# A change to a kernel

A Trainium2 kernel in Tile for eight cores. Each change is traced through the code before it is run; then its result is given, and at the end why.

## The inputs

From the reference program:

~~~python
kernel_name = 'mk_conv_preact_d4_conv_nchw32_r4_824ed0'
~~~

The reference program's inputs, by name, type and shape, before any split over the cores:

~~~text
x: bfloat16 [16, 32, 64, 64]
L0_conv_weights_r: bfloat16 [4, 32, 32, 8, 16]
L0_conv_weights_i: bfloat16 [4, 32, 32, 8, 16]
L1_conv_gain: bfloat16 [1, 6]
L2_conv_weight: bfloat16 [32, 32, 5, 5]
L3_conv_weights: bfloat16 [32, 32, 64, 64]
~~~

## The kernel

This version passes the check below.

~~~python
import numpy as np
import ml_dtypes
from concourse import mybir
from concourse.libnrt import PhysicalAddress, get_dma_mask_from_physical, logical_to_physical_core_id
BF = mybir.dt.bfloat16
FP = mybir.dt.float32
ALU = mybir.AluOpType
ACT = mybir.ActivationFunctionType
AX = mybir.AxisListType
GROUPS = [list(range(8))]
ALL = ("core_a", "core_b", "hbm")
def input_shard_spec():
    return {
        "x": (ALL, None, None, None),
        "L0_conv_weights_r": (None, None, None, None, ALL),
        "L0_conv_weights_i": (None, None, None, None, ALL),
        "L3_conv_weights": (ALL, None, None, None),
    }
def make_consts():
    C, F = {}, {}
    n = np.arange(64)
    th = 2*np.pi*np.outer(n, n)/64
    cos, sin = np.cos(th), np.sin(th)
    e2 = np.eye(2)
    kxs = list(range(14)) + list(range(50, 64))
    def fwd(halves, extra, order, dc):
        blk = {"r": cos, "-r": -cos, "i": -sin, "-i": sin}
        cols = []
        for a in range(2):
            for k in zip(*halves):
                for kk in k:
                    cols += [blk[order[a][0]][kk], blk[order[a][1]][kk]]
        if extra is not None:
            for a in range(2):
                cols += [blk[order[a][0]][extra], blk[order[a][1]][extra]]
        m = np.array(cols).T
        w = m.shape[1] + (2 if dc else 0)
        out = np.zeros((2, 64, 2, w))
        for p in range(2):
            out[p, :, p, :m.shape[1]] = m
            if dc:
                out[p, :, p, -1] = 0.5
                out[1-p, :, p, -1] = -0.5
        return out.reshape(128, 2*w)
    xo = (("i", "r"), ("-r", "i"))
    C["f0"] = fwd((kxs[:14], kxs[14:]), None, xo, True)
    bd = lambda m: np.kron(e2, m)
    il = lambda m: np.kron(m, e2)
    ib = lambda m: np.einsum("ij,bc->ibcj", m, e2).reshape(2*m.shape[0], 2*m.shape[1])
    c16, s16 = cos[:16].T.copy(), sin[:16].T.copy()
    c16z = c16.copy(); c16z[:, 0] = 0
    C["c0"], C["s0"], C["c0z"] = bd(c16), bd(s16), bd(c16z)
    o16 = np.zeros((64, 16)); o16[:, 0] = 1
    C["on0"] = bd(o16)
    C["avg"] = np.full((128, 128), 1/8192)
    C["ident"] = np.eye(128)
    al = np.full((16, 1), 2.0); al[0] = 1
    es = lambda r, i: np.concatenate([il(r), il(i)], 1)
    C["e0"] = np.concatenate([es(al*cos[:16], al*sin[:16]), es(-al*sin[:16], al*cos[:16])], 0)
    def fin(cr, ci):
        K = cr.shape[0]
        out = np.zeros((2, 2, 2, 2, K, 2, 64))
        for gb in range(2):
            for p in range(2):
                out[0, gb, gb, p, :, p] = cr
                out[1, gb, gb, p, :, p] = ci
        return np.concatenate(list(out.reshape(4, 4*K, 128)), 1)
    C["g0"] = fin(cos[kxs]/4096, -sin[kxs]/4096)
    q = np.arange(8)
    F8 = [np.ones(8)/np.sqrt(8)]
    fr = [0]
    for k in (1, 2, 3):
        F8 += [np.cos(2*np.pi*k*q/8)/2, np.sin(2*np.pi*k*q/8)/2]
        fr += [k, k]
    F8 += [np.cos(np.pi*q)/np.sqrt(8)]
    fr = np.array(fr + [4])
    B8 = np.kron(np.eye(8), np.array(F8).T)
    C["b1"] = bd(B8)
    C["b2"] = il(B8)
    C["b3"] = il(B8.T)
    hp = lambda m: np.einsum("ij,pq->pijq", m, e2).reshape(128, 128)
    C["b4"] = hp(B8.T)
    C["idp"] = hp(np.eye(64))
    sm = np.zeros((64, 64)); df = np.zeros((64, 64))
    for o in range(64):
        for d, a, b in ((-1, 1, -1), (0, 2, 0), (1, 1, 1)):
            if 0 <= o+d < 64:
                sm[o+d, o] += a
                df[o+d, o] += b
    C["sob"] = np.tile(np.concatenate([sm, df], 1)/32, (2, 1))
    C["dw"], C["sw"] = il(df), il(sm)
    C["pavg"] = il(np.kron(np.eye(8), np.ones((8, 8)))/64)
    C["bones"] = il(np.ones((64, 64))/64)
    C["wtm"] = np.repeat(np.kron(np.eye(8), np.ones((8, 1))), 2, 0)
    pad = np.zeros((64, 68))
    for j, s in enumerate([1] + list(range(64)) + [62, 61, 2]):
        pad[s, j] = 1
    C["pad"] = il(pad)
    C["on2"] = il(np.ones((64, 1)))
    half = (range(16), range(16, 32))
    C["fk"] = fwd(half, 32, xo, False)
    C["k1"] = bd(cos)
    C["k2"] = bd(sin)
    C["f3"] = fwd(half, 32, xo, True)
    c64z = cos.copy(); c64z[:, 0] = 0
    o64 = np.zeros((64, 64)); o64[:, 0] = 1
    C["c3"], C["s3"], C["c3z"], C["c3n"], C["on3"] = ib(cos), ib(sin), ib(c64z), ib(-cos), ib(o64)
    rb = lambda m: m.reshape(8, 8, 2, 256).transpose(0, 2, 1, 3).reshape(128, 256)
    C["e3r"] = rb(es(cos, sin))
    C["e3i"] = rb(es(-sin, cos))
    cr = 2*cos[:32].copy(); cr[0] = 1
    ci = -2*sin[:32]; ci[0] = cos[32]
    g3 = np.zeros((2, 4, 4, 32, 4, 16))
    for o in range(4):
        for i, m in enumerate((cr/4096, ci/4096)):
            g3[i, :, o, :, o] = m.reshape(32, 16, 4).transpose(2, 0, 1)
    C["g3"] = np.concatenate(list(g3.reshape(8, 128, 64)), 1)
    c = np.arange(128) % 32
    F["q"] = (c[:, None]//2 == c[None]//2)/8192.0
    P, NB = 8, 6
    ky = np.arange(P, dtype=np.float32); ky = np.minimum(ky, P-ky)
    kx = np.arange(P//2+1, dtype=np.float32)
    r = np.sqrt(ky[:, None]**2 + kx[None]**2)
    r = np.clip(r/np.float32(np.sqrt(2.0*(P//2)**2)+1e-08), 0, 1).astype(np.float32)
    cen = np.linspace(0, 1, NB).astype(np.float32)
    w = np.maximum(1 - np.abs(r[None]-cen[:, None, None])/np.float32(1/(NB-1)), 0)
    w = w/(w.sum(0, keepdims=True)+1e-8)
    hf = (r >= 0.6).astype(np.float32)
    wk = w[:, fr][:, :, fr]
    hk = hf[fr][:, fr]
    F["mw"] = np.repeat(np.tile(np.transpose(wk, (2, 0, 1)), (8, 1, 1)), 2, 0).reshape(128, 48)
    F["hf"] = np.repeat(np.tile(0.5*hk.T, (8, 1)), 2, 0)
    F["gm"] = (np.arange(128)[:, None] % 32 // 2 == np.arange(16)[None]) * 1.0
    C["ones"] = np.ones((128, 1))
    F["sg"] = np.where(np.arange(128) // 32 % 2 == 0, -1.0, 1.0)[:, None]
    F["bm"] = np.tile(np.eye(2), (64, 1))
    F["avf"] = np.full((128, 128), 1/8192)
    C["b2n"] = -np.sqrt(8)*C["b2"]
    F["sob1"] = np.tile(-C["sob"].sum(0, keepdims=True), (128, 1))
    F["bmb"] = np.kron(np.eye(2), np.ones((64, 1)))
    return C, F
FIRST = ("f0", "avg", "c0", "s0", "c0z", "on0", "fk", "ones")
SECOND = ("ident", "e0", "g0")
def kernel(tc, ins, outs):
    nc = tc.nc
    x, out = ins["x"], outs[0]
    C, F = make_consts()
    V, S, T, G = nc.vector, nc.scalar, nc.tensor, nc.gpsimd
    with tc.sbuf_pool(name="sb", bufs=1) as sb, \
         tc.psum_pool(name="ps", bufs=5) as pp, \
         tc.psum_pool(name="pk", bufs=3) as pk, \
         tc.manual_schedule(engines={mybir.EngineType.PE, mybir.EngineType.Activation, mybir.EngineType.DVE}):
        mm, tp = T.matmul, T.transpose
        def ps():
            return pp.tile([128, 512], FP, name="ps", tag="ps")
        def psb():
            return pp.tile([128, 1024], BF, name="ps", tag="ps")
        def psk():
            return pk.tile([128, 512], FP, name="pk", tag="pk")
        turn = [0]
        def evac(o, i):
            turn[0] += 1
            if turn[0] % 2:
                V.tensor_copy(o, i)
            else:
                S.copy(o, i)
        x0 = sb.tile([128, 16, 2, 64], BF, name="x0")
        xv = x.rearrange("b (g p) h w -> (p h) g b w", p=2)
        def load_x():
            for g in (0, 8):
                for b in range(2):
                    nc.sync.dma_start(out=x0[:, g:g + 8, b], in_=xv[:, g:g + 8, b])
        K = {}
        def load_consts(names, tag, eng):
            mats = []
            for n in names:
                m = np.zeros((128, C[n].shape[1]), np.float32)
                m[:C[n].shape[0]] = C[n]
                mats.append(m)
            arr = np.concatenate(mats, 1).astype(ml_dtypes.bfloat16)
            d = nc.inline_tensor(arr, name="cst_" + tag)
            t = sb.tile([128, arr.shape[1]], BF, name="cs_" + tag)
            ld = eng.dma_start(out=t[:], in_=d[:, :])
            o = 0
            for n in names:
                K[n] = t[:, o:o + C[n].shape[1]]
                o += C[n].shape[1]
            return ld
        load_consts(FIRST, "a", nc.scalar)
        load_x()
        fp = np.concatenate([F["q"], F["mw"], F["hf"], F["gm"], F["sg"], F["bm"], F["avf"], -F["sg"], F["sob1"], F["bmb"]], 1).astype(np.float32)
        fd = nc.inline_tensor(fp, name="cst_f")
        ft = sb.tile([128, fp.shape[1]], FP, name="cs_f")
        nc.sync.dma_start(out=ft[:], in_=fd[:, :])
        Q, MW, HF, GM, SG = ft[:, 0:128], ft[:, 128:176], ft[:, 176:184], ft[:, 184:200], ft[:, 200:201]
        SOB1 = ft[:, 332:460]
        BMB = ft[:, 460:462]
        BM, AVF, SG2 = ft[:, 201:203], ft[:, 203:331], ft[:, 331:332]
        W0 = sb.tile([128, 2, 2, 32, 16], BF, name="W0")
        for hf in range(2):
            bs = slice(0, 4, 3) if hf == 0 else slice(1, 3)
            wr = ins["L0_conv_weights_r"][bs].rearrange("b i o x y -> i b (o x y)")
            wi = ins["L0_conv_weights_i"][bs].rearrange("b i o x y -> i b (o x y)")
            for row, ver, w in ((0, 0, wi), (0, 1, wr), (1, 0, wr), (1, 1, wi)):
                lo = hf * 64 + row * 32
                nc.sync.dma_start(out=W0[lo:lo + 32, :, ver].rearrange("i b o z -> i b (o z)"), in_=w)
        Wk = sb.tile([128, 32, 2, 64], BF, name="Wk")
        wv = ins["L3_conv_weights"].rearrange("(a b) c h w -> a h b c w", a=2)
        def load_k(c, n):
            return [nc.sync.dma_start(out=Wk[64 * a:64 * a + 64, c:c + n, b], in_=wv[a][:, b, c:c + n])
                    for a in range(2) for b in range(2)]
        load_k(0, 8)
        load_k(8, 12)
        T0 = sb.tile([128, 32, 2, 14], BF, name="T0")
        G.memset(T0[64:128].rearrange("p o a k -> p (o a k)"), 0.0)
        V2 = sb.tile([128, 32, 8, 5], BF, name="V2")
        G.memset(V2[:], 0.0)
        gn = sb.tile([128, 6], BF, name="gn")
        nc.sync.dma_start(out=gn[:], in_=ins["L1_conv_gain"][0:1, :].to_broadcast([128, 6]))
        def late(loads, after):
            for i in loads:
                tc.add_manual_dep(i.ins, after.ins.name,
                                  mybir.DependencyInfo(mybir.DependencyClass.Sync, mybir.DependencyReason.DATA),
                                  reason="leave the DMA queues to the exchange before it")
        def loads_2():
            cw = ins["L2_conv_weight"].rearrange("o c u v -> c o (u v)")
            return [load_consts(tuple(n for n in C if n not in FIRST + SECOND), "c", nc.sync)] + [
                nc.sync.dma_start(out=V2[32 * hr:32 * hr + 32, :, hr:hr + 5, :].rearrange("c o u v -> c o (u v)"), in_=cw)
                for hr in range(4)]
        wu = sb.tile([128, 512], BF, name="wu")
        V.memset(wu[:], 0.0)
        wq = sb.tile([128, 1], FP, name="wq")
        S.activation(wq[:], wu[:, 0:1], ACT.Sqrt)
        pid = nc.partition_id()
        def busy(n, pool=None):
            p = (pool or psk)()
            for _ in range(n):
                mm(p[:], lhsT=wu[:, 0:128], rhs=wu[:], start=True, stop=True)
        W0c = sb.tile([128, 14, 2, 2, 32], BF, name="W0c")
        KB = [sb.tile([128, 8, 8, 2, 2, 8, 4], BF, name=f"KB{i}", tag=f"big{i}") for i in range(2)]
        KN = sb.tile([128, 8, 2, 2, 8, 4], BF, name="KN")
        G.memset(KN[:], 0.0)
        V.memset(KB[0][0:64, :, :, 1].rearrange("p k w v r m -> p (k w) (v r m)"), 0.0)
        V.memset(KB[1][0:64, 0:4, :, 1].rearrange("p k w v r m -> p (k w) (v r m)"), 0.0)
        G.memset(KB[1][0:64, 4:8, :, 1].rearrange("p k w v r m -> p (k w) (v r m)"), 0.0)
        for i in range(2):
            G.memset(KB[i][64:128, :, :, 0].rearrange("p k w v r m -> p (k w) (v r m)"), 0.0)
        def relay0():
            for bd, lo, n in ((0, 0, 6), (1, 6, 8)):
                o = W0c[:, lo:lo + n].rearrange("p k y v o -> p v o k y")
                i = W0[:, bd, :, :, 0:2 * n].rearrange("p v o (k y) -> p v o k y", y=2)
                V.tensor_scalar(o[:, 0], i[:, 0], SG, None, ALU.mult)
                last = V.tensor_copy(o[:, 1], i[:, 1])
            return last
        Ks = sb.tile([128, 8, 17, 8, 4], BF, name="Ks")
        G.memset(Ks[64:128, :, 16].rearrange("p s w o -> p s (w o)"), 0.0)
        X3 = [sb.tile([128, 8, 2, 9 - i, 8], BF, name=f"X3{i}") for i in range(2)]
        G.memset(X3[0][64:128, :, :, 8], 0.0)
        kturn, kpool = [0], [psk]
        def kevac(o, i, eng):
            kturn[0] += 1
            if eng == "V" or (eng is None and kturn[0] % 2):
                V.tensor_copy(o, i)
            else:
                S.copy(o, i)
        YK = sb.tile([128, 2, 132, 32], BF, name="YK", tag="k17")
        def kgen():
            for c in range(32):
                p = psk()
                mm(p[:, 0:264], lhsT=Wk[:, c].rearrange("p a w -> p (a w)"), rhs=K["fk"], start=True, stop=True)
                yield [(YK[:, :, :, c], p[:, 0:264].rearrange("p (a k) -> p a k", a=2))]
            for kp in range(0, 17, 2):
                m, n = (128, 2) if kp < 16 else (64, 1)
                pr = [kpool[kp // 2 % len(kpool)]() for _ in range(2)]
                for j in range(n):
                    for a in range(2):
                        for i in range(2):
                            col = 64 * i + 4 * (kp + j) if kp < 16 else 128 + 2 * i
                            for b in range(2):
                                mm(pr[b][0:m, (2 * j + a) * 64:(2 * j + a) * 64 + 64],
                                   lhsT=YK[64 * b:64 * b + 64, a, col:col + m // 32].rearrange("p k c -> p (k c)"),
                                   rhs=K[("k1", "k2")[i]][64 * b:64 * b + 64, 64 * b:64 * b + 64], start=i == 0, stop=i == 1)
                yield [(Ks[0:m, :, kp + j, :, b::2].rearrange("p s k a -> p a s k"),
                        pr[b][0:m, 128 * j:128 * j + 128].rearrange("p (a s k) -> p a s k", a=2, s=8))
                       for b in range(2) for j in range(n)] if n == 1 else [
                       (Ks[0:m, :, kp:kp + n, :, b::2].rearrange("p s n k a -> p n a s k"),
                        pr[b][0:m, 0:128 * n].rearrange("p (n a s k) -> p n a s k", a=2, s=8, n=n)) for b in range(2)]
        kit = kgen()
        kwait = []
        def kmm(n):
            for _ in range(n):
                o = next(kit, None)
                if o is not None:
                    kwait.append(o)
        def kev(n, eng=None):
            for _ in range(n):
                if kwait:
                    for o, i in kwait.pop(0):
                        kevac(o, i, eng)
        def ksteps(n, eng=None):
            for _ in range(n):
                kmm(1)
                kev(1, eng)
        def a2a(dst, src):
            with tc.collective(replica_groups=GROUPS, shared_outs=[dst[:]], sems=1) as cc:
                (recv,) = cc.sems
                cc.remote_dma_broadcast_einops(dst[:], src[:], remote_sem=recv, rearrange="R p S f -> S p R f")
                cc.wait_inc(recv, 16, acquire=[dst[:]])
        def a2a2(dst, src):
            with tc.collective(replica_groups=GROUPS, shared_outs=[d[:] for d in dst], sems=2) as cc:
                for i in range(2):
                    cc.remote_dma_broadcast_einops(dst[i][:], src[i], remote_sem=cc.sems[i], rearrange="R p S f -> S p R f")
                for i in range(2):
                    cc.wait_inc(cc.sems[i], 16, acquire=[dst[i][:]])
        def rstd(name, mean, e2, n, meanwhile=None, eps=1e-5):
            v = sb.tile([128, n], FP, name=name + "_v")
            V.tensor_tensor(v[:], mean, mean, ALU.mult)
            V.scalar_tensor_tensor(v[:], e2, eps, v[:], ALU.add, ALU.subtract)
            r = sb.tile([128, n], FP, name=name + "_r")
            S.activation(r[:], v[:], ACT.Sqrt)
            if meanwhile:
                meanwhile()
            ready[name] = V.reciprocal(r[:], r[:])
            return r
        bw = lambda t: t.rearrange("p g (b w) -> p g b w", b=2)
        out_r, ready = {}, {}
        def rstd_c(name, ms):
            t = sb.tile([128, 4, 16], FP, name=name + "_t")
            V.tensor_tensor(t[:].rearrange("p (k b) g -> p k b g", k=2), ms[:].rearrange("p (k g b) -> p k b g", g=16, b=2),
                            GM.unsqueeze(1).unsqueeze(1).to_broadcast([128, 2, 2, 16]), ALU.mult)
            yield
            s = sb.tile([128, 4], FP, name=name + "_sel")
            V.tensor_reduce(s[:], t[:], AX.X, ALU.add)
            yield
            out_r[name] = rstd(name, s[:, 0:2], s[:, 2:4], 2)
        def stats_w(name, xt, sq):
            p = ps()
            for k, t in enumerate((xt, sq)):
                for hb in range(16):
                    mm(p[:, 2 * k:2 * k + 2], lhsT=t[:, 4 * hb:4 * hb + 4].rearrange("p h c -> p (h c)"),
                             rhs=K["on2"], start=hb == 0, stop=hb == 15)
            s = sb.tile([128, 4], FP, name=name + "_s")
            V.tensor_copy(s[:], p[:, 0:4])
            kev(1, "S")
            busy(2, ps)
            p2 = ps()
            mm(p2[:, 0:4], lhsT=Q, rhs=s[:], start=True, stop=True)
            kmm(1)
            busy(2, ps)
            ms = sb.tile([128, 4], FP, name=name + "_ms")
            V.tensor_copy(ms[:], p2[:, 0:4])
            return ms
        def stats1(p, xt, sq, gs):
            for k, t in enumerate((xt, sq)):
                for g in gs:
                    mm(p[:, 16 * k + g:16 * k + g + 1], lhsT=t[:, g], rhs=K["ones"], start=True, stop=True)
        def sums(p, mask, name):
            t = sb.tile([128, 2, 16, 2], FP, name=name)
            V.tensor_tensor(t[:], p[:, 0:32].rearrange("p (k g) -> p k g", k=2).unsqueeze(3).to_broadcast([128, 2, 16, 2]),
                            mask.unsqueeze(1).unsqueeze(1).to_broadcast([128, 2, 16, 2]), ALU.mult)
            return t
        x0f = x0[:].rearrange("p g b w -> p g (b w)")
        busy(7)
        sq0 = sb.tile([128, 16, 128], BF, name="sq0", tag="sq")
        Y0 = sb.tile([128, 114, 32], BF, name="Y0", tag="Y")
        pst = psk()
        def fwd(Y, xt, f, w, gs, eng):
            for g in gs:
                p = ps()
                mm(p[:, 0:2 * w], lhsT=xt[:, g], rhs=f, start=True, stop=True)
                o, i = Y[:, :, 2 * g:2 * g + 2].rearrange("p k c -> p c k"), p[:, 0:2 * w].rearrange("p (c k) -> p c k", c=2)
                if eng[g] == "V":
                    V.tensor_copy(o, i)
                else:
                    S.copy(o, i)
        e0 = "SSSSVSVSVSVSVSVS"
        def sq_0(h):
            V.tensor_tensor(sq0[:, h:h + 8], x0f[:, h:h + 8], x0f[:, h:h + 8], ALU.mult)
        sq_0(0)
        fwd(Y0, x0f, K["f0"], 114, range(0, 6), e0)
        stats1(pst, x0f, sq0, range(0, 8))
        fwd(Y0, x0f, K["f0"], 114, range(6, 8), e0)
        sq_0(8)
        stats1(pst, x0f, sq0, range(8, 16))
        sm0 = sums(pst, BMB, "sm0")
        fwd(Y0, x0f, K["f0"], 114, range(8, 11), e0)
        p0 = psk()
        mm(p0[:, 0:64], lhsT=AVF, rhs=sm0[:].rearrange("p k g b -> p (k g b)"), start=True, stop=True)
        ms0 = sb.tile([128, 64], FP, name="ms0")
        fwd(Y0, x0f, K["f0"], 114, range(11, 12), e0)
        V.tensor_copy(ms0[:], p0[:, 0:64])
        c0 = rstd_c("n0", ms0)
        for g in range(12, 16):
            fwd(Y0, x0f, K["f0"], 114, (g,), e0)
            if g in (13, 14):
                next(c0)
        for _ in c0:
            pass
        r0 = out_r["n0"]
        late(load_k(20, 12), ready["n0"])
        X0 = sb.tile([128, 8, 2, 14, 2], BF, name="X0")
        p = ps()
        pv = p[:, 0:448].rearrange("p (k b y) -> p k b y", b=2, y=16)
        def lhs(Y, col, n):
            return Y[:, col:col + n].rearrange("p k c -> p (k c)")
        for kp in range(14):
            o = pv[:, kp]
            if kp == 0:
                mm(o[0:64], lhsT=lhs(Y0, 0, 2), rhs=K["c0z"], start=True, stop=False)
                mm(o[0:64], lhsT=lhs(Y0, 112, 2), rhs=K["on0"], start=False, stop=False)
                mm(o[0:64], lhsT=lhs(Y0, 56, 2), rhs=K["s0"], start=False, stop=True)
                mm(o[64:128], lhsT=lhs(Y0, 2, 2), rhs=K["c0"], start=True, stop=False)
                mm(o[64:128], lhsT=lhs(Y0, 58, 2), rhs=K["s0"], start=False, stop=True)
            else:
                mm(o, lhsT=lhs(Y0, 4 * kp, 4), rhs=K["c0"], start=True, stop=False)
                mm(o, lhsT=lhs(Y0, 56 + 4 * kp, 4), rhs=K["s0"], start=False, stop=True)
        for b in range(2):
            x0_out = V.tensor_scalar(X0[:, :, b].rearrange("p s k y -> p k s y"),
                            pv[:, :, b].rearrange("p k (s y) -> p k s y", y=2), r0[:, b:b + 1], None, ALU.mult)
        X0r = sb.tile([128, 8, 56], BF, name="X0r")
        a2a(X0r, X0[:].rearrange("p s b k y -> p s (b k y)"))
        late([load_consts(SECOND, "b", nc.sync)], x0_out)
        relay0()
        ksteps(7, "S")
        xr = X0r[:].rearrange("p r (b k y) -> p (r b) k y", k=14, y=2)
        p = ps()
        pv0 = p[:, 0:448].rearrange("p (k y r) -> p k y r", k=14, y=2)
        w0v = W0c[:].rearrange("p k y v o -> p k y (v o)")
        for kp in range(14):
            for y in range(2):
                for hf in range(2):
                    lo = 64 * hf
                    mm(pv0[lo:lo + 64, kp, y],
                             lhsT=w0v[lo:lo + 64, kp, y],
                             rhs=xr[lo:lo + 64, :, kp, y], start=True, stop=True)
        P0 = sb.tile([128, 8, 2, 2, 14], BF, name="P0")
        for y in range(2):
            evac(P0[:, :, y].rearrange("p s b k -> p k s b"), pv0[:, :, y].rearrange("p k (s b) -> p k s b", b=2))
        D0 = sb.tile([128, 8, 56], BF, name="D0")
        a2a(D0, P0[:].rearrange("p s y b k -> p s (y b k)"))
        ksteps(8)
        d0v = D0[:].rearrange("p r (z k) -> p (r z) k", k=14)
        for n, (k0, k1) in enumerate(((0, 4), (4, 8), (8, 11), (11, 14))):
            p = psb()
            for kp in range(k0, k1):
                tp(p[0:32, (kp - k0) * 128:(kp - k0 + 1) * 128], d0v[:, :, kp], K["ident"])
            pv = p[0:32, 0:128 * (k1 - k0)].rearrange("p (k a r o) -> p r a o k", a=2, r=2, o=32)
            for r in range(2):
                ld = (S.copy if n % 2 else V.tensor_copy)(
                    T0[32 * r:32 * r + 32, :, :, k0:k1].rearrange("p o a k -> p a o k"), pv[:, r])
            if n == 0:
                late(loads_2(), ld)
        ksteps(3, "S")
        Vs = sb.tile([112, 8, 2, 128], BF, name="Vs")
        t0f = T0[:].rearrange("p o a k -> p (o a k)")
        for q0 in range(0, 8, 2):
            p = ps()
            for j in range(2):
                mm(p[0:112, j * 256:(j + 1) * 256], lhsT=t0f[:, 112 * (q0 + j):112 * (q0 + j) + 112], rhs=K["e0"],
                   start=True, stop=True)
            evac(Vs[:, q0:q0 + 2].rearrange("p q r w -> p (q r w)"), p[0:112])
        x1 = sb.tile([128, 16, 128], BF, name="x1")
        x0q = x0[:].rearrange("p (q a) b w -> p a q w b", a=2)
        x1q = x1[:].rearrange("p (q a) (w b) -> p a q w b", a=2, b=2)
        mt = sb.tile([128, 6, 8], FP, name="mt")
        V.tensor_tensor(mt[:], MW.rearrange("p (n k) -> p n k", k=8), gn[:].unsqueeze(2).to_broadcast([128, 6, 8]), ALU.mult)
        m0 = sb.tile([128, 8], FP, name="m0")
        V.tensor_reduce(m0[:], mt[:].rearrange("p n k -> p k n"), AX.X, ALU.add)
        V.tensor_scalar(m0[:], m0[:], 0.0, None, ALU.max)
        m1 = sb.tile([128, 8], FP, name="m1")
        V.tensor_tensor(m1[:], m0[:], HF, ALU.mult)
        pst = ps()
        sq1 = sb.tile([128, 16, 128], BF, name="sq1", tag="sq")
        p1 = []
        for n in range(4):
            gb, qh = divmod(n, 2)
            p = ps()
            for r in range(2):
                mm(p[:], lhsT=K["g0"][0:112, (2 * r + gb) * 128:(2 * r + gb + 1) * 128],
                   rhs=Vs[:, 4 * qh:4 * qh + 4, r], start=r == 0, stop=r == 1 and not qh)
            if qh:
                mm(p[:].rearrange("p (q w b) -> p q w b", b=2, w=64), lhsT=K["ident"],
                   rhs=x0q[:, gb, 4 * qh:4 * qh + 4], start=False, stop=True)
            p1.append(p)
        gsl = [slice(8 * (n % 2) + n // 2, 8 * (n % 2) + n // 2 + 7, 2) for n in range(4)]
        def x1_out(n):
            gb, qh = divmod(n, 2)
            i, o = p1[n][:].rearrange("p (q w b) -> p q w b", b=2, w=64), x1q[:, gb, 4 * qh:4 * qh + 4]
            if qh:
                S.copy(o, i)
            else:
                V.tensor_tensor(o, i, x0q[:, gb, 4 * qh:4 * qh + 4], ALU.add)
        def x1_sq(n):
            if n % 2:
                V.tensor_tensor(sq1[:, gsl[n]], x1[:, gsl[n]], x1[:, gsl[n]], ALU.mult)
            else:
                S.activation(sq1[:, gsl[n]], x1[:, gsl[n]], ACT.Square)
        x1_out(0)
        x1_out(1)
        x1_out(2)
        x1_sq(0)
        x1_sq(1)
        x1_out(3)
        x1_sq(2)
        x1_sq(3)
        for n in range(4):
            stats1(pst, x1, sq1, range(gsl[n].start, gsl[n].stop, 2))
            if n < 2:
                busy(1)
        sm1 = sums(pst, BM, "sm1")
        pa = ps()
        mm(pa[:, 0:64], lhsT=AVF, rhs=sm1[:].rearrange("p k g b -> p (k g b)"), start=True, stop=True)
        kmm(3)
        kev(3, "S")
        ms1 = sb.tile([128, 64], FP, name="ms1")
        V.tensor_copy(ms1[:], pa[:, 0:64])
        mbm = sb.tile([128, 16, 2], FP, name="mbm")
        def mean_b():
            V.tensor_tensor(mbm[:], ms1[:, 0:32].rearrange("p (g b) -> p g b", b=2), BM.unsqueeze(1).to_broadcast([128, 16, 2]), ALU.mult)
        ksteps(1, "S")
        busy(3)
        r1 = rstd("n1", ms1[:, 0:32], ms1[:, 32:64], 32, mean_b)
        x1n = sb.tile([128, 16, 128], BF, name="x1n")
        wbv = lambda t, g, n: t[:, g:g + n].rearrange("p g (w b) -> p g w b", b=2)
        gb4 = lambda t, g, n: t[:, 2 * g:2 * g + 2 * n].rearrange("p (g b) -> p g b", b=2).unsqueeze(2).to_broadcast([128, n, 64, 2])
        def norm_v(g, n, eng=V):
            eng.tensor_tensor(wbv(x1n, g, n), wbv(x1, g, n), gb4(r1[:], g, n), ALU.mult)
        def norm_s(g):
            for b in range(2):
                k = 2 * g + b
                S.activation(x1n[:, g, b::2], x1[:, g, b::2], ACT.Copy, scale=r1[:, k:k + 1])
        pe = ps()
        norm_v(0, 2)
        norm_v(2, 2)
        norm_v(4, 3)
        norm_v(7, 2)
        norm_v(9, 2, G)
        norm_v(11, 2, G)
        for g in (13, 14, 15):
            norm_s(g)
        mrb = sb.tile([128, 16, 2], FP, name="mrb")
        V.tensor_tensor(mrb[:], mbm[:], r1[:].rearrange("p (g b) -> p g b", b=2), ALU.mult)
        mrs = sb.tile([128, 1], FP, name="mrs")
        V.tensor_reduce(mrs[:], mrb[:].rearrange("p g b -> p (g b)"), AX.X, ALU.add)
        for n, g in enumerate((0, 1, 2, 3, 13, 4, 5, 6, 14, 9, 10, 7, 8, 15, 11, 12)):
            mm(pe[:, 0:128], lhsT=x1n[:, g], rhs=K["sob"], start=n == 0, stop=n == 15)
            if n in (1, 4, 7):
                ksteps(1, "S")
        xm = sb.tile([128, 128], BF, name="xm")
        V.scalar_tensor_tensor(xm[:], SOB1, mrs[:], pe[:, 0:128], ALU.mult, ALU.add)
        mrg = sb.tile([128, 16], FP, name="mrg")
        V.tensor_reduce(mrg[:], mrb[:], AX.X, ALU.add)
        mrh = sb.tile([128, 2, 16], BF, name="mrh")
        V.tensor_copy(mrh[:, 0], mrg[:])
        V.tensor_tensor(mrh[:, 1], mrg[:], mrh[:, 0], ALU.subtract)
        p = psk()
        mm(p[:, 0:64], lhsT=K["dw"], rhs=xm[:, 0:64], start=True, stop=True)
        mm(p[:, 64:128], lhsT=K["sw"], rhs=xm[:, 64:128], start=True, stop=True)
        p1 = []
        for g0 in range(0, 16, 4):
            q = ps()
            for j in range(4):
                mm(q[:, 128 * j:128 * j + 128], lhsT=x1n[:, g0 + j], rhs=K["b1"], start=True, stop=True)
            p1.append(q)
        A1 = sb.tile([128, 32, 64], BF, name="A1", tag="t1")
        def a1(k):
            S.copy(A1[:, 8 * k:8 * k + 8].rearrange("p c h -> p (c h)"), p1[k][:])
        ed = sb.tile([128, 128], FP, name="ed")
        S.activation(ed[:], p[:, 0:128], ACT.Square)
        a1(0)
        e2 = sb.tile([128, 64], FP, name="e2")
        V.scalar_tensor_tensor(e2[:], ed[:, 0:64], 1e-6, ed[:, 64:128], ALU.add, ALU.add)
        S.activation(e2[:], e2[:], ACT.Sqrt)
        a1(1)
        a1(2)
        a1(3)
        Sr = sb.tile([128, 8], FP, name="Sr")
        V.tensor_reduce(Sr[:], e2[:].rearrange("p (t a) -> p t a", a=8), AX.X, ALU.add)
        Srb = sb.tile([128, 8], BF, name="Srb")
        V.tensor_copy(Srb[:], Sr[:])
        Sx = sb.tile([128, 8, 8], BF, name="Sx")
        V.tensor_tensor(Sx[:], Srb[:].unsqueeze(2).to_broadcast([128, 8, 8]),
                        K["wtm"].unsqueeze(1).to_broadcast([128, 8, 8]), ALU.mult)
        p = psk()
        mm(p[:, 0:64], lhsT=K["bones"], rhs=Sx[:].rearrange("p a b -> p (a b)"), start=True, stop=True)
        mm(p[:, 64:72], lhsT=K["pavg"], rhs=Srb[:], start=True, stop=True)
        p2 = []
        A2 = sb.tile([128, 32, 64], BF, name="A2", tag="t2")
        for k in range(4):
            q = ps()
            mm(q[:], lhsT=K["b2"], rhs=A1[:, 8 * k:8 * k + 8], start=True, stop=False)
            for i in range(2):
                mm(q[:].rearrange("p (g z k) -> p g z k", g=4, k=8)[:, :, :, 0], lhsT=K["b2n"],
                   rhs=mrh[:, i, 4 * k:4 * k + 4].unsqueeze(2).to_broadcast([128, 4, 16]), start=False, stop=i == 1)
            p2.append(q)
        A2r = sb.tile([128, 16, 64], BF, name="A2r")
        for k in range(2):
            S.copy(A2r[:, 8 * k:8 * k + 8].rearrange("p c h -> p (c h)"), p2[2 + k][:])
        ksteps(7, "S")
        mx = sb.tile([128, 4], FP, name="mx")
        V.tensor_reduce(mx[:, 0:1], p[:, 0:64], AX.X, ALU.max)
        V.tensor_reduce(mx[:, 1:2], p[:, 0:64], AX.X, ALU.min)
        V.scalar_tensor_tensor(mx[:, 2:3], mx[:, 0:1], 1e-6, mx[:, 1:2], ALU.add, ALU.subtract)
        V.reciprocal(mx[:, 3:4], mx[:, 2:3])
        ee = sb.tile([128, 8], FP, name="ee")
        V.tensor_scalar(ee[:], p[:, 64:72], mx[:, 1:2], mx[:, 3:4], ALU.subtract, ALU.mult)
        Gm = sb.tile([128, 8, 8], FP, name="Gm")
        V.tensor_tensor(Gm[:], ee[:].unsqueeze(2).to_broadcast([128, 8, 8]), m1[:].unsqueeze(1).to_broadcast([128, 8, 8]), ALU.mult)
        V.tensor_tensor(Gm[:], Gm[:], m0[:].unsqueeze(1).to_broadcast([128, 8, 8]), ALU.add)
        gmf = Gm[:].rearrange("p a b -> p (a b)").unsqueeze(1).to_broadcast([128, 8, 64])
        Gb = sb.tile([128, 64], BF, name="Gb")
        V.tensor_copy(Gb[:], Gm[:].rearrange("p a b -> p (a b)"))
        for k in range(2):
            V.tensor_tensor(A2[:, 16 + 8 * k:24 + 8 * k], A2r[:, 8 * k:8 * k + 8], Gb[:].unsqueeze(1).to_broadcast([128, 8, 64]), ALU.mult)
        for k in range(2):
            V.tensor_tensor(A2[:, 8 * k:8 * k + 8], p2[k][:].rearrange("p (c h) -> p c h", h=64), gmf, ALU.mult)
        A3 = sb.tile([128, 16, 128], BF, name="A3", tag="t3")
        for g0 in (8, 12, 0, 4):
            p = ps()
            for j in range(4):
                g = g0 + j
                mm(p[:, 128 * j:128 * j + 128], lhsT=A2[:, 2 * g:2 * g + 2].rearrange("p c h -> p (c h)"), rhs=K["b3"], start=True, stop=True)
            (V.tensor_copy if g0 == 4 else S.copy)(A3[:, g0:g0 + 4].rearrange("p g m -> p (g m)"), p[:])
        sq2 = sb.tile([128, 64, 32], BF, name="sq2", tag="sq")
        x2 = sb.tile([128, 68, 32], BF, name="x2")
        for g0 in (8, 12, 0, 4):
            p = ps()
            for j in range(4):
                g = g0 + j
                mm(p[:, 128 * j:128 * j + 128], lhsT=A3[:, g], rhs=K["b4"], start=True, stop=False)
                mm(p[:, 128 * j:128 * j + 128], lhsT=x1[:, g], rhs=K["idp"], start=False, stop=True)
            v = g0 in (12, 4)
            (V.tensor_copy if v else S.copy)(x2[:, 1:65, 2 * g0:2 * g0 + 8].rearrange("p h (g c) -> p g h c", c=2),
                                             p[:].rearrange("p (g h c) -> p g h c", g=4, c=2))
            xs, sq = x2[:, 1:65, 2 * g0:2 * g0 + 8], sq2[:, :, 2 * g0:2 * g0 + 8]
            if v:
                V.tensor_tensor(sq, xs, xs, ALU.mult)
            else:
                S.activation(sq, xs, ACT.Square)
        for d, s_ in ((0, 2), (65, 63), (66, 62), (67, 3)):
            G.tensor_copy(x2[:, d], x2[:, s_])
        kmm(1)
        ms2 = stats_w("n2", x2[:, 1:65], sq2[:])
        r2 = rstd("n2", ms2[:, 0:2], ms2[:, 2:4], 2)
        kev(1, "S")
        nb2 = sb.tile([128, 2], FP, name="nb2")
        V.scalar_tensor_tensor(nb2[:], ms2[:, 0:2], -1.0, r2[:], ALU.mult, ALU.mult)
        X4 = sb.tile([128, 17, 68, 2], BF, name="X4")
        def pad_x(i0):
            n = 3 if i0 else 2
            p = ps()
            for j in range(n):
                mm(p[:, 136 * j:136 * j + 136], lhsT=x2[:, 4 * (i0 + j):4 * (i0 + j) + 4].rearrange("p h c -> p (h c)"),
                         rhs=K["pad"], start=True, stop=True)
            pv = p[:, 0:136 * n].rearrange("p (i w b) -> p i w b", b=2, w=68)
            V.tensor_scalar(X4[:, i0:i0 + n, :, 0], pv[:, :, :, 0], r2[:, 0:1], nb2[:, 0:1], ALU.mult, ALU.add)
            S.activation(X4[:, i0:i0 + n, :, 1], pv[:, :, :, 1], ACT.Identity, bias=nb2[:, 1:2], scale=r2[:, 1:2])
        for i0 in (0, 2, 5, 8):
            pad_x(i0)
        kpool.append(ps)
        ksteps(2)
        sq3 = sb.tile([128, 32, 64], BF, name="sq3", tag="sq")
        Kr = sb.tile([128, 8, 17, 8, 4], BF, name="Kr")
        Kx = sb.tile([128, 8, 17, 8, 4], BF, name="Kx")
        def k_exchange():
            a2a(Kr[:].rearrange("p r k w m -> p r (k w m)"), Ks[:].rearrange("p s k w a -> p s (k w a)"))
            for lo in range(0, 128, 64):
                for i in range(2):
                    nc.sync.dma_start(out=Kx[lo + 32 * i:lo + 32 * i + 32].rearrange("p r k w m -> p (r k w m)"),
                                      in_=Kr[lo + 32 - 32 * i:lo + 64 - 32 * i].rearrange("p r k w m -> p (r k w m)"))
        def krelay(v, k, n, eng):
            src = Kx if v else Kr
            for hf in range(2):
                ph = slice(64 * hf, 64 * hf + 64)
                if k == 16:
                    if hf:
                        continue
                    o, i = KN[ph, :, hf, v].rearrange("p w r m -> p r w m"), src[ph, :, 16]
                else:
                    o = KB[k // 8][ph, :, :, hf, v].rearrange("p k w r m -> p r (k w) m")
                    i = src[ph, :, k:k + n].rearrange("p r k w m -> p r (k w) m")
                if v:
                    eng.tensor_copy(o, i)
                else:
                    eng.tensor_scalar(o, i, SG[ph], None, ALU.mult)
        x3 = sb.tile([128, 32, 64], BF, name="x3")
        for h0 in range(0, 16, 4):
            p = ps()
            pv = p[:].rearrange("p (o h r) -> p o h r", h=4, r=4)
            for j in range(4):
                n = 0
                for dib in range(2):
                    for v in range(5):
                        mm(pv[:, :, j], lhsT=X4[:, h0 + j + dib, 4 - v:68 - v].rearrange("p w b -> p (w b)"),
                                 rhs=V2[:, :, 4 - 4 * dib:8 - 4 * dib, v], start=n == 0, stop=n == 9)
                        n += 1
            if h0 == 0:
                pad_x(11)
                pad_x(14)
            if h0 == 0:
                kmm(2)
            if h0 == 4:
                kmm(3)
            o = x3[:, :, 4 * h0:4 * h0 + 16]
            V.tensor_tensor(o, p[:].rearrange("p (o h) -> p o h", h=16),
                            x2[:, 1 + 4 * h0:17 + 4 * h0].rearrange("p h c -> p c h"), ALU.add)
            if h0 == 0:
                kev(2)
            if h0 == 4:
                kev(3)
                k_exchange()
            V.tensor_tensor(sq3[:, :, 4 * h0:4 * h0 + 16], o, o, ALU.mult)
            if h0 == 8:
                krelay(0, 0, 8, V)
                krelay(1, 16, 1, G)
                krelay(1, 0, 8, G)
                krelay(1, 8, 8, G)
        x3h = sb.tile([128, 16, 128], BF, name="x3h")
        for n in range(4):
            p = psb()
            for j in range(4):
                g = 4 * n + j
                tp(p[:, 128 * j:128 * j + 128], x3[:, 2 * g:2 * g + 2].rearrange("p c h -> p (c h)"), K["ident"])
            (V.tensor_copy if n % 2 else S.copy)(x3h[:, 4 * n:4 * n + 4].rearrange("p g m -> p (g m)"), p[:, 0:512])
        pst = psk()
        for g in range(16):
            mm(pst[:, 2 * g:2 * g + 2], lhsT=x3[:, 2 * g:2 * g + 2].rearrange("p c h -> p (c h)"), rhs=K["on2"], start=True, stop=True)
        sm3 = sb.tile([128, 64], FP, name="sm3")
        ms3 = sb.tile([128, 64], FP, name="ms3")
        Y3 = sb.tile([128, 134, 32], BF, name="Y3", tag="Y")
        e3 = "SVSVSVSVSVSVSVSS"
        fwd(Y3, x3h, K["f3"], 134, range(0, 4), e3)
        for g in range(16):
            mm(pst[:, 32 + 2 * g:34 + 2 * g], lhsT=sq3[:, 2 * g:2 * g + 2].rearrange("p c h -> p (c h)"), rhs=K["on2"],
               start=True, stop=True)
        V.tensor_copy(sm3[:], pst[:, 0:64])
        fwd(Y3, x3h, K["f3"], 134, range(4, 8), e3)
        p3 = psk()
        mm(p3[:, 0:64], lhsT=AVF, rhs=sm3[:], start=True, stop=True)
        fwd(Y3, x3h, K["f3"], 134, range(8, 9), e3)
        busy(1)
        fwd(Y3, x3h, K["f3"], 134, range(9, 11), e3)
        V.tensor_copy(ms3[:], p3[:, 0:64])
        c3 = rstd_c("n3", ms3)
        for g in range(11, 16):
            if g in (12, 14):
                next(c3)
            fwd(Y3, x3h, K["f3"], 134, (g,), e3)
            if g in (11, 14):
                busy(1)
        for _ in c3:
            pass
        r3 = out_r["n3"]
        for k0, n in ((0, 4), (4, 4), (16, 1), (8, 4), (12, 2), (14, 2)):
            p = ps()
            for j in range(n):
                kp = k0 + j
                o = p[:, 128 * j:128 * j + 128]
                if kp == 0:
                    mm(o[0:64], lhsT=lhs(Y3, 0, 2), rhs=K["c3z"], start=True, stop=False)
                    mm(o[0:64], lhsT=lhs(Y3, 132, 2), rhs=K["on3"], start=False, stop=False)
                    mm(o[0:64], lhsT=lhs(Y3, 64, 2), rhs=K["s3"], start=False, stop=True)
                    mm(o[64:128], lhsT=lhs(Y3, 2, 2), rhs=K["c3"], start=True, stop=False)
                    mm(o[64:128], lhsT=lhs(Y3, 66, 2), rhs=K["s3"], start=False, stop=True)
                elif kp == 16:
                    mm(o[0:64], lhsT=lhs(Y3, 128, 2), rhs=K["s3"], start=True, stop=False)
                    mm(o[0:64], lhsT=lhs(Y3, 130, 2), rhs=K["c3n"], start=False, stop=True)
                else:
                    mm(o, lhsT=lhs(Y3, 4 * kp, 4), rhs=K["c3"], start=True, stop=False)
                    mm(o, lhsT=lhs(Y3, 64 + 4 * kp, 4), rhs=K["s3"], start=False, stop=True)
            m = 64 if k0 == 16 else 128
            pv = p[0:m, 0:128 * n].rearrange("p (j b s k) -> p b s j k", b=2, s=8, k=8)
            xo, kk = X3[8 <= k0 < 16], 8 if k0 == 16 else k0 % 8
            V.tensor_scalar(xo[0:m, :, 0, kk:kk + n], pv[:, 0], r3[0:m, 0:1], None, ALU.mult)
            S.activation(xo[0:m, :, 1, kk:kk + n], pv[:, 1], ACT.Copy, scale=r3[0:m, 1:2])
        X3r = [sb.tile([128, 8, 144 - 16 * i], BF, name=f"X3r{i}") for i in range(2)]
        a2a2(X3r, [t[:].rearrange("p s b k w -> p s (b k w)") for t in X3])
        krelay(0, 16, 1, V)
        krelay(0, 8, 8, V)
        busy(2)
        xr = sb.tile([128, 4, 4, 128], BF, name="xr", tag="t1")
        for q in range(4):
            p = psb()
            for hl in range(4):
                tp(p[:, 128 * hl:128 * hl + 128], x3[:, 8 * q:8 * q + 8, hl::4].rearrange("p c h -> p (c h)"), K["ident"])
            S.copy(xr[:, q].rearrange("p l m -> p (l m)"), p[:, 0:512])
        busy(2)
        xr3 = [X3r[i][:].rearrange("p r (b k w) -> p (r b) k w", k=9 - i, w=8) for i in range(2)]
        kr3 = [t[:].rearrange("p k w a v r m -> p k w (a v r m)") for t in KB]
        P3 = [sb.tile([128, 8, 2, 8, 8], BF, name=f"P3{i}", tag=f"p3{i}") for i in range(2)]
        for k0 in range(0, 16, 2):
            p = ps()
            pv = p[:, 0:256].rearrange("p (k w r) -> p k w r", k=2, w=8)
            i = k0 // 8
            for j in range(2):
                kp = k0 + j
                for w in range(8):
                    mm(pv[:, j, w], lhsT=kr3[i][:, kp - 8 * i, w], rhs=xr3[i][:, :, kp - 8 * i, w], start=True, stop=kp > 0)
                    if kp == 0:
                        mm(pv[:, j, w], lhsT=KN[:, w].rearrange("p a v r m -> p (a v r m)"), rhs=xr3[0][:, :, 8, w],
                           start=False, stop=True)
            evac(P3[i][:, :, :, :, k0 % 8:k0 % 8 + 2].rearrange("p s b w k -> p k w (s b)"), pv)
        D3 = [sb.tile([128, 8, 128], BF, name=f"D3{i}") for i in range(2)]
        a2a2(D3, [t[:].rearrange("p s b w k -> p s (b w k)") for t in P3])
        busy(2)
        d3v = [D3[i][:].rearrange("p r (z k) -> p (r z) k", k=8) for i in range(2)]
        T3 = sb.tile([128, 2, 32, 2, 16], BF, name="T3")
        for k0 in range(0, 16, 4):
            if k0 == 8:
                busy(2)
            p = psb()
            for j in range(4):
                tp(p[:, 128 * j:128 * j + 128], d3v[k0 // 8][:, :, k0 % 8 + j], K["ident"])
            pv = p[:, 0:512].rearrange("p (k a r o) -> p r a o k", a=2, o=32, r=2)
            for r in range(2):
                (S.copy if k0 % 8 else V.tensor_copy)(T3[:, r, :, :, k0:k0 + 4].rearrange("p o a k -> p a o k"), pv[:, r])
        busy(1)
        U3 = sb.tile([128, 8, 2, 128], BF, name="U3")
        t3f = T3[:].rearrange("p r o a k -> p r (o a k)")
        of = sb.tile([128, 4, 2, 4, 64], BF, name="of")
        pf = [None] * 4
        def inverse(n):
            q, j = divmod(n, 2)
            if j == 0:
                pf[q] = ps()
            p = psk()
            for r, e in ((0, "e3r"), (1, "e3i")):
                mm(p[:, 0:256], lhsT=t3f[:, r, 128 * n:128 * n + 128], rhs=K[e], start=r == 0, stop=r == 1)
            S.copy(U3[:, n].rearrange("p r w -> p (r w)"), p[:, 0:256])
        def final(n, js):
            q = n // 2
            for hl in range(4):
                for r in range(2):
                    for j in js:
                        mm(pf[q][64 * j:64 * j + 64, 128 * hl:128 * hl + 128],
                           lhsT=K["g3"][:, (4 * r + hl) * 64:(4 * r + hl) * 64 + 64],
                           rhs=U3[:, 2 * q + j, r], start=r == 0, stop=r == 1)
        def finish(q, lo, hi):
            V.tensor_tensor(of[lo:hi, q].rearrange("p b l w -> p l w b"),
                            pf[q][lo:hi].rearrange("p (l w b) -> p l w b", l=4, b=2),
                            xr[lo:hi, q].rearrange("p l (w b) -> p l w b", b=2), ALU.add)
        inverse(0)
        inverse(1)
        for n in range(2):
            final(n, (n,))
            inverse(n + 2)
            finish(0, 64 * n, 64 * n + 64)
        for q in range(1, 4):
            if q < 3:
                inverse(2 * q + 2)
                inverse(2 * q + 3)
            final(2 * q, (0, 1))
            finish(q, 0, 128)
        every2 = [sb.tile([128, 2, 7, 512], BF, name=f"every{i}", tag=f"big{i}") for i in range(2)]
        every = [every2[q // 2][:, q % 2] for q in range(4)]
        ov = out.rearrange("b (q c) (h l) w -> q (c h) b (l w)", q=4, l=4)
        chunks = [(0, 0, 64), (0, 64, 128), (1, 0, 128), (2, 0, 128), (3, 0, 128)]
        with tc.collective(replica_groups=GROUPS, shared_outs=[t[:] for t in every2], sems=5) as cc:
            for n, (q, lo, hi) in enumerate(chunks):
                for arm in tc.SwitchCoreId([mybir.EngineType.Pool], n=512):
                    rank = arm.logical % 8
                    base = arm.logical - rank
                    at = [logical_to_physical_core_id(base + r, arm.node_id_4) for r in range(8)]
                    if rank:
                        pa = PhysicalAddress.from_phys(at[0], node_id=arm.node_id_4)
                        cc.remote_dma(every[q][lo:hi, rank - 1], of[lo:hi, q].rearrange("p b l w -> p (b l w)"),
                                      remote_sem=cc.sems[n], pid=pa.pnc, routing_id=pa.rid,
                                      dma_engine_mask=get_dma_mask_from_physical(arm.pa.phys, at[0]))
                    else:
                        cc.wait_entry_barrier(synchronizes=[every[q][lo:hi]])
                        cc.wait_inc(cc.sems[n], sum(bin(get_dma_mask_from_physical(a, at[0])).count("1") for a in at[1:]),
                                    acquire=[every[q][lo:hi]])
                with tc.If(pid == 0):
                    if n < 2:
                        nc.sync.dma_start(out=ov[q][lo:hi, 0:2], in_=of[lo:hi, q].rearrange("p b l w -> p b (l w)"))
                    nc.sync.dma_start(out=ov[q][lo:hi, 2:16], in_=every[q][lo:hi].rearrange("p r (b f) -> p (r b) f", b=2))
                    if n == 1:
                        for k in range(1, 4):
                            nc.sync.dma_start(out=ov[k][:, 0:2], in_=of[:, k].rearrange("p b l w -> p b (l w)"))
~~~

## The check

Each version is built for the chip and then run in the instruction-level simulator with its race detector on. The run must end, and the outputs must be finite and agree with the reference within bounds. A version can fail by a data race, a semaphore race, a deadlock, NaN or inf, wrong values, a read of memory that it has not written, or a refusal by the build. The simulator fills memory that was never written with NaN and refuses most reads of bytes that still belong to an earlier tile. Tile gives a tile its slot at its first write; tiles of one tag take their slots in the order in which the code first writes them, while other ready work may be reordered; a deadlock over slots is found when the kernel is built.

## Change 1, to the kernel above

~~~diff
--- before.py
+++ after.py
@@ -210,7 +210,6 @@
             return [nc.sync.dma_start(out=Wk[64 * a:64 * a + 64, c:c + n, b], in_=wv[a][:, b, c:c + n])
                     for a in range(2) for b in range(2)]
         load_k(0, 8)
-        load_k(8, 12)
         T0 = sb.tile([128, 32, 2, 14], BF, name="T0")
         G.memset(T0[64:128].rearrange("p o a k -> p (o a k)"), 0.0)
         V2 = sb.tile([128, 32, 8, 5], BF, name="V2")
@@ -342,9 +341,11 @@
             s = sb.tile([128, 4], FP, name=name + "_s")
             V.tensor_copy(s[:], p[:, 0:4])
             kev(1, "S")
-            busy(2, ps)
+            kmm(1)
+            busy(1, ps)
             p2 = ps()
             mm(p2[:, 0:4], lhsT=Q, rhs=s[:], start=True, stop=True)
+            kev(1, "S")
             kmm(1)
             busy(2, ps)
             ms = sb.tile([128, 4], FP, name=name + "_ms")
@@ -373,31 +374,34 @@
                     V.tensor_copy(o, i)
                 else:
                     S.copy(o, i)
-        e0 = "SSSSVSVSVSVSVSVS"
+        e0 = "SSSVSSSSVSVSVSVS"
         def sq_0(h):
             V.tensor_tensor(sq0[:, h:h + 8], x0f[:, h:h + 8], x0f[:, h:h + 8], ALU.mult)
+        def fwd0(*g):
+            fwd(Y0, x0f, K["f0"], 114, g, e0)
         sq_0(0)
-        fwd(Y0, x0f, K["f0"], 114, range(0, 6), e0)
+        fwd0(0, 1, 2, 3)
+        sq_0(8)
+        fwd0(4, 5, 6)
         stats1(pst, x0f, sq0, range(0, 8))
-        fwd(Y0, x0f, K["f0"], 114, range(6, 8), e0)
-        sq_0(8)
         stats1(pst, x0f, sq0, range(8, 16))
         sm0 = sums(pst, BMB, "sm0")
-        fwd(Y0, x0f, K["f0"], 114, range(8, 11), e0)
+        fwd0(7, 8)
         p0 = psk()
         mm(p0[:, 0:64], lhsT=AVF, rhs=sm0[:].rearrange("p k g b -> p (k g b)"), start=True, stop=True)
         ms0 = sb.tile([128, 64], FP, name="ms0")
-        fwd(Y0, x0f, K["f0"], 114, range(11, 12), e0)
         V.tensor_copy(ms0[:], p0[:, 0:64])
         c0 = rstd_c("n0", ms0)
-        for g in range(12, 16):
-            fwd(Y0, x0f, K["f0"], 114, (g,), e0)
-            if g in (13, 14):
-                next(c0)
+        fwd0(9, 10)
+        next(c0)
+        fwd0(11, 12)
+        next(c0)
+        fwd0(13, 14)
+        fwd0(15)
         for _ in c0:
             pass
         r0 = out_r["n0"]
-        late(load_k(20, 12), ready["n0"])
+        late(load_k(8, 12), ready["n0"])
         X0 = sb.tile([128, 8, 2, 14, 2], BF, name="X0")
         p = ps()
         pv = p[:, 0:448].rearrange("p (k b y) -> p k b y", b=2, y=16)
@@ -435,10 +439,13 @@
                              rhs=xr[lo:lo + 64, :, kp, y], start=True, stop=True)
         P0 = sb.tile([128, 8, 2, 2, 14], BF, name="P0")
         for y in range(2):
-            evac(P0[:, :, y].rearrange("p s b k -> p k s b"), pv0[:, :, y].rearrange("p k (s b) -> p k s b", b=2))
+            p0_out = (S.copy if y else V.tensor_copy)(
+                P0[:, :, y].rearrange("p s b k -> p k s b"), pv0[:, :, y].rearrange("p k (s b) -> p k s b", b=2))
         D0 = sb.tile([128, 8, 56], BF, name="D0")
         a2a(D0, P0[:].rearrange("p s y b k -> p s (y b k)"))
-        ksteps(8)
+        late(load_k(20, 12), p0_out)
+        ksteps(6)
+        ksteps(2, "S")
         d0v = D0[:].rearrange("p r (z k) -> p (r z) k", k=14)
         for n, (k0, k1) in enumerate(((0, 4), (4, 8), (8, 11), (11, 14))):
             p = psb()
@@ -511,15 +518,15 @@
         pa = ps()
         mm(pa[:, 0:64], lhsT=AVF, rhs=sm1[:].rearrange("p k g b -> p (k g b)"), start=True, stop=True)
         kmm(3)
-        kev(3, "S")
+        kev(2, "S")
         ms1 = sb.tile([128, 64], FP, name="ms1")
         V.tensor_copy(ms1[:], pa[:, 0:64])
         mbm = sb.tile([128, 16, 2], FP, name="mbm")
         def mean_b():
             V.tensor_tensor(mbm[:], ms1[:, 0:32].rearrange("p (g b) -> p g b", b=2), BM.unsqueeze(1).to_broadcast([128, 16, 2]), ALU.mult)
-        ksteps(1, "S")
         busy(3)
         r1 = rstd("n1", ms1[:, 0:32], ms1[:, 32:64], 32, mean_b)
+        kev(1, "S")
         x1n = sb.tile([128, 16, 128], BF, name="x1n")
         wbv = lambda t, g, n: t[:, g:g + n].rearrange("p g (w b) -> p g w b", b=2)
         gb4 = lambda t, g, n: t[:, 2 * g:2 * g + 2 * n].rearrange("p (g b) -> p g b", b=2).unsqueeze(2).to_broadcast([128, n, 64, 2])
@@ -544,8 +551,9 @@
         V.tensor_reduce(mrs[:], mrb[:].rearrange("p g b -> p (g b)"), AX.X, ALU.add)
         for n, g in enumerate((0, 1, 2, 3, 13, 4, 5, 6, 14, 9, 10, 7, 8, 15, 11, 12)):
             mm(pe[:, 0:128], lhsT=x1n[:, g], rhs=K["sob"], start=n == 0, stop=n == 15)
-            if n in (1, 4, 7):
+            if n == 1:
                 ksteps(1, "S")
+        ksteps(2, "S")
         xm = sb.tile([128, 128], BF, name="xm")
         V.scalar_tensor_tensor(xm[:], SOB1, mrs[:], pe[:, 0:128], ALU.mult, ALU.add)
         mrg = sb.tile([128, 16], FP, name="mrg")
@@ -596,7 +604,8 @@
         A2r = sb.tile([128, 16, 64], BF, name="A2r")
         for k in range(2):
             S.copy(A2r[:, 8 * k:8 * k + 8].rearrange("p c h -> p (c h)"), p2[2 + k][:])
-        ksteps(7, "S")
+        ksteps(4, "S")
+        busy(1)
         mx = sb.tile([128, 4], FP, name="mx")
         V.tensor_reduce(mx[:, 0:1], p[:, 0:64], AX.X, ALU.max)
         V.tensor_reduce(mx[:, 1:2], p[:, 0:64], AX.X, ALU.min)
@@ -620,7 +629,14 @@
             for j in range(4):
                 g = g0 + j
                 mm(p[:, 128 * j:128 * j + 128], lhsT=A2[:, 2 * g:2 * g + 2].rearrange("p c h -> p (c h)"), rhs=K["b3"], start=True, stop=True)
+            if g0 in (8, 12):
+                kmm(2 if g0 == 8 else 1)
             (V.tensor_copy if g0 == 4 else S.copy)(A3[:, g0:g0 + 4].rearrange("p g m -> p (g m)"), p[:])
+            if g0 == 12:
+                kev(2, "V")
+            if g0 == 4:
+                kmm(1)
+                kev(2, "V")
         sq2 = sb.tile([128, 64, 32], BF, name="sq2", tag="sq")
         x2 = sb.tile([128, 68, 32], BF, name="x2")
         for g0 in (8, 12, 0, 4):
@@ -639,6 +655,8 @@
                 S.activation(sq, xs, ACT.Square)
         for d, s_ in ((0, 2), (65, 63), (66, 62), (67, 3)):
             G.tensor_copy(x2[:, d], x2[:, s_])
+        busy(2)
+        kpool.append(ps)
         kmm(1)
         ms2 = stats_w("n2", x2[:, 1:65], sq2[:])
         r2 = rstd("n2", ms2[:, 0:2], ms2[:, 2:4], 2)
@@ -657,8 +675,6 @@
             S.activation(X4[:, i0:i0 + n, :, 1], pv[:, :, :, 1], ACT.Identity, bias=nb2[:, 1:2], scale=r2[:, 1:2])
         for i0 in (0, 2, 5, 8):
             pad_x(i0)
-        kpool.append(ps)
-        ksteps(2)
         sq3 = sb.tile([128, 32, 64], BF, name="sq3", tag="sq")
         Kr = sb.tile([128, 8, 17, 8, 4], BF, name="Kr")
         Kx = sb.tile([128, 8, 17, 8, 4], BF, name="Kx")
@@ -700,14 +716,14 @@
             if h0 == 0:
                 kmm(2)
             if h0 == 4:
-                kmm(3)
+                kmm(4)
             o = x3[:, :, 4 * h0:4 * h0 + 16]
             V.tensor_tensor(o, p[:].rearrange("p (o h) -> p o h", h=16),
                             x2[:, 1 + 4 * h0:17 + 4 * h0].rearrange("p h c -> p c h"), ALU.add)
             if h0 == 0:
                 kev(2)
             if h0 == 4:
-                kev(3)
+                kev(4)
                 k_exchange()
             V.tensor_tensor(sq3[:, :, 4 * h0:4 * h0 + 16], o, o, ALU.mult)
             if h0 == 8:
~~~

### Trace

1. The hunks in the diff's order.
 - `load_k(8, 12)` leaves the early DMA list (Wk slices 8..19).
 - `stats_w`: `kmm(1)` then `busy(1, ps)` before `p2`, and `kev(1, "S")` after its matmul.
 - New `e0` string, `fwd0`, and a new order of `sq_0`, `stats1`, `fwd` and the steps of `c0` (tiles Y0, sq0, pst, p0).
 - `late(load_k(8, 12), ready["n0"])` replaces the load of slices 20..31.
 - P0 is evacuated by `p0_out`; `late(load_k(20, 12), p0_out)` follows; `ksteps(8)` becomes 6 + 2.
 - Around `n1`: `kev(2)`, a later `kev(1, "S")`, and `ksteps(1)` removed.
 - In the `sob` loop: `ksteps(1)` at n == 1, then `ksteps(2)`.
 - `ksteps(7)` becomes `ksteps(4)` plus `busy(1)`.
 - The A3 loop gains `kmm` and `kev`.
 - `busy(2)` and an earlier `kpool.append(ps)`; the later append and `ksteps(2)` go.
 - At h0 == 4, 3 becomes 4.

2. Step totals. `kgen` yields 32 row steps (c = 0..31) and 9 column steps (kp = 0, 2, .., 16), 41 in all. Running total of `kmm`: 7, 15, 18, 21 after `kmm(3)`, 22, 24, 28. The A3 loop runs g0 = 8, 12, 0, 4: 30, 31, 31, 32. Then 33 before `stats_w`, 34 and 35 inside it, 37 at h0 == 0, 41 at h0 == 4. For `kev`: 18, 20, 21, 22, 24, 28, then 30 at g0 == 12, 32 at g0 == 4, 33 and 34 in `stats_w`, 35 after `r2`, 37, 41. Both reach 41 before `k_exchange()` reads Ks. Nothing is left behind.

3. Does a column step read YK before it is complete? Step 33 is the first to read `YK[64 * b:..., a, col:...]`, and it needs all 32 channels. The `kev(2, "V")` at g0 == 4 writes c30 and c31, and step 33 is issued afterwards, by the `kmm(1)` following the append. The dependency is traced in that order, so no unwritten YK is read. `k1` and `k2` come with `loads_2`, traced long before.

4. Wk availability. Steps 1..7 read c0..6, from `load_k(0, 8)`. Steps 8..15 read c7..14; c8 onward comes from the load tied to `ready["n0"]`, traced earlier. c20 is first read by step 21, in `kmm(3)`; its load is traced after the D0 exchange, earlier still. Every slice has its writer traced first.

5. Can the moved loads form a cycle? `p0_out` ends as the `S.copy` of y = 1, whose inputs are X0r, W0c and the pv0 matmuls. The only Wk slices in front of it on PE are c0..6, which depend on no held load. The SP loads that W0c needs were issued earlier. `ready["n0"]` depends on x0, f0 and ft only. Thus each held DMA waits for work that does not need that DMA.

6. First transform. V runs sq_0(0), evac g3, sq_0(8), `sums`, evac g8, the `ms0` copy, and so on. PE runs g0..6, both `stats1`, g7, g8, the p0 matmul. `stats1` for 8..15 follows `sq_0(8)`. From PE, `sums` needs only the statistics matmuls; evac g8 needs fwd g8, which does not wait on p0; `ms0` follows p0. The five ps slots are recycled by evacuations whose producers are earlier on PE. All sixteen g appear: 0-3, 4-6, 7-8, 9-10, 11-12, 13-14, 15. The `e0` string has 16 letters. `rstd_c` yields twice, gets two `next`, and the final loop runs `rstd`.

7. P0 evacuation. y = 0 goes to V and y = 1 to S, as turns 1 and 2 did. Two fewer `evac` turns keep the parity for Vs and P3. Both engines read the pv0 bank; the Trainium skill's PSUM page says two engines in one bank and quadrant collide, and the dependency tracking serializes same-bank pairs within a tensor.

8. psk slots (3) in the row phase. After `kmm(3)` all three hold c18..20; `kev(2)` frees two; `busy(3)` takes one; the last is evacuated after the S sqrt of `n1`. That sqrt needs `ms1`, not a later PE instruction. In the A3 loop, 2 + 1 steps occupy three slots at g0 == 12. The older `p` (pavg, bones) must be free: its last reader is the `ee` instruction, emitted earlier on V. The `busy(1)` tile has no reader beyond PE. `kev(2, "V")` frees two, g0 == 4 adds one, and `kev(2, "V")` clears the queue.

9. Column phase around `stats_w`. `kpool` is now [psk, ps] from kp = 0, so kp//2 even takes psk and odd takes ps. kp0 takes two psk. In `stats_w`: p is one ps, kp2 two ps, `busy(1, ps)` one, p2 one: exactly five, with the x2 tiles already having their readers in the queues. The S evacuation of kp2 needs no later PE work. kp4 takes two psk after kp0's evacuation. `busy(2, ps)` reuses a released slot.

10. Does h0 == 4 overfill the pools? `kmm(4)` issues kp10 (ps, 2), kp12 (psk, 2), kp14 (ps, 2), kp16 (psk, 2). ps: the conv tile plus 4 is five, which fits. psk: four tiles against three slots, while `kev(4)` is emitted after all four. The last kp16 tile needs kp12's release. Its two evacuations sit on V and S behind the x3 add (needing the conv tile, already complete on PE) and kp10's evacuations (matmuls complete). Neither needs kp16. PE pauses, the evacuations run, and PE resumes; there is no cycle. In the passing version `kmm(3)` covered kp12, kp14 and kp16, with the same four psk tiles. At h0 == 0, kp6 takes two ps and kp8 two psk, with the conv tile and two pad tiles: five ps.

11. Legality. The added `kev` calls copy fp32 PSUM to bf16 SBUF on V or S. Added `busy` tiles write a bank that nothing reads. `pe` accumulates in its own bank while `ksteps` uses psk banks, so no `first_mm` clears its bits. SBUF does not grow.

12. Weighing. The riskiest new access is the four-step batch at h0 == 4: a psk tile waits for an evacuation written later in the text. It is closed by that evacuation, `kev(4)`, depending only on earlier PE work. A small doubt remains over the held loads and the exactly full ps pool. The forecast is a pass.

Verdict before the run: it passes the check (chance of passing: 88 in 100).

### Result

The version passed the check.

## Why change 1 passed

A near version read memory that it had not written, or went out of bounds:

~~~text
concourse.bass_interp.WorkerFailure: Worker process crashed during simulation: 2 (exit code 1), 5 (exit code 1), 7 (exit code 1)
Worker 2 raised RuntimeError: Attempt to read data for sbuf tensor Ks_155 (id: 20) accessed memory that's partially uninitialized
(The other workers' errors are in this exception's `raised`, and on stderr.)
~~~

From that version to this one:

~~~diff
--- before.py
+++ after.py
@@ -717,5 +717,5 @@
                 kmm(2)
             if h0 == 4:
-                kmm(3)
+                kmm(4)
             o = x3[:, :, 4 * h0:4 * h0 + 16]
             V.tensor_tensor(o, p[:].rearrange("p (o h) -> p o h", h=16),
@@ -724,5 +724,5 @@
                 kev(2)
             if h0 == 4:
-                kev(3)
+                kev(4)
                 k_exchange()
             V.tensor_tensor(sq3[:, :, 4 * h0:4 * h0 + 16], o, o, ALU.mult)
~~~

The risk is the step count of `kgen`. It yields 32 row steps and nine column steps (`range(0, 17, 2)`), 41 in all, and `k_exchange()` reads all of `Ks`. The rule comes from the code: every step must be issued by `kmm` and evacuated by `kev` before that call.

Change 1 removes steps in several places, including `ksteps(2)` after the padding, so 37 steps are done after h0 == 0. At h0 == 4, `kmm(4)` issues kp 10, 12, 14 and 16, and `kev(4)` writes them to `Ks`. Both counts reach 41.

The near version had `kmm(3)` and `kev(3)` there, so it stopped at 40. The step left out is kp == 16, which alone writes `Ks[0:m, :, kp + j, ...]` with m = 64 for column 16. The memset covers only `Ks[64:128, :, 16]`, so partitions 0 to 63 of that column stayed unwritten. The message names `Ks_155` as "partially uninitialized", which fits; it names the tensor, while the reading instruction is likely the exchange's send.

Four steps also ask for four `psk` tiles against three slots. The last waits for the release of a kp == 12 tile, whose evacuation needs only earlier PE work. The passing build bears out that no slot cycle exists.

The trace in hindsight. The forecast was right. Step 2 decided it: 41 yields, with `kmm` and `kev` both reaching 41 before `k_exchange()`; the recount agrees, and the near version's 40 confirms that this count matters. Step 10's slot argument, four `psk` tiles against three slots, is supported by the pass.

Step 5 is false in "depends on x0, f0 and ft only": `stats1` also multiplies by `K["ones"]`. That constant sits in the same early `FIRST` load, so the absence of a cycle still follows.

The pass settles, for the build and simulator, the doubt of step 12 over the held loads and the full `ps` pool. It settles nothing about the chip (not run).

To carry over. When a change redistributes the steps of a generator over a kernel, add up every issue and every evacuation up to the first whole-tile read, and compare both with the number of yields. Then check the largest batch against the pool's slots.
